# Graph attention layer, then gated recurrent message passing over a sparse adjacency

A Trainium2 kernel in raw Bass, and a series of changes to it. Each change is traced through the code, then its result is given.

The kernel handles N = 8192 nodes as 64 row tiles in NG = 16 groups of G = 4. In the first block ScalarE, TensorE and VectorE build the projected rows, and the GpSimd queue stores them in `wh_table`. VectorE then finds each row's neighbours: two go into the row's own slots, the others into a list of 128 slots shared by the tile, so every partition holds three slots per tile. The GpSimd queue gathers table rows into `rows_in` and adjacency values into `vals_in`, two parities deep; VectorE weighs them, TensorE sums them, and a second block repeats the gather from `g_table` and runs the recurrent gates, with a dense path if the `checks` overflow. Counting semaphores order the engines, and `link` makes VectorE wait for its own previous instruction.

## The inputs

The reference program's inputs, by name, type and shape:

~~~text
x: float32 [8192, 128]
adj: float32 [8192, 8192]
L0_gnn_weight: float32 [128, 128]
L0_gnn_att_weight: float32 [4, 64]
L1_gnn_W_msg: float32 [128, 128]
L1_gnn_b_msg: float32 [128]
L1_gnn_W_ih: float32 [384, 128]
L1_gnn_W_hh: float32 [384, 128]
L1_gnn_b_ih: float32 [384]
L1_gnn_b_hh: float32 [384]
~~~

## The kernel

This version passes the check below. Parts that the changes do not touch are left out, as marked.

~~~python
from contextlib import ExitStack
import numpy as np
import concourse.bass as bass
from concourse import mybir
F32 = mybir.dt.float32
BF16 = mybir.dt.bfloat16
I32 = mybir.dt.int32
ALU = mybir.AluOpType
ACT = mybir.ActivationFunctionType
AX = mybir.AxisListType
P = 128
N, D = 8192, 128
H = 4
F = D // H
T = N // P
G = 4
NG = T // G
ALPHA = 0.2
BIG = 9.0e15
EPS = 1e-5
SLOTS = 4
BITS = 14
IBITS = 10
WORDS = 592
HALF = WORDS // 2
LAST = N - (BITS - 1) * WORDS
CUT = (0, BITS // 2 * WORDS, N)
PIECE = CUT[1]
SEG = [(0, HALF // 2), (HALF // 2, HALF)]
CAND = 4 * 8
LEVELS = 3
K = 16
KR = K - 2
NEI0 = (127 + IBITS) * WORDS
W_DMAS = 4 + 2 * H + 9
TW = D + H
assert WORDS <= 1 << IBITS and BITS + IBITS <= 24 and WORDS == 2 * HALF and 0 < LAST <= WORDS
def gat_gru_kernel(nc, x, adj, weight, att, W_msg, b_msg, W_ih, W_hh, b_ih, b_hh, out):
    ctx = ExitStack()
    with ctx:
        def sb(name, shape, dt=F32):
            return ctx.enter_context(nc.sbuf_tensor(name, shape, dt))
        def sem(name):
            return ctx.enter_context(nc.semaphore(name))
        wh_table = nc.dram_tensor("wh_table", [N, TW], F32, kind="Internal").ap()
        g_table = nc.dram_tensor("g_table", [N, D], F32, kind="Internal").ap()
# ... lines 47 to 87 left out
        taken2 = sb("taken2", [P, G, LEVELS * CAND])
        nbr = sb("nbr", [P, G, K])
        first2 = sb("first2", [P, G, 2])
        send = sb("send", [P, G, K])
        rest = sb("rest", [P, G])
# ... lines 93 to 96 left out
        picked = sb("picked", [P, G, KR])
        edge_j = sb("edge_j", [P, G])
        idx = sb("idx", [P, G, 3], I32)
        row_f = sb("row_f", [P, G, 3])
        row_i = sb("row_i", [P, G, 3], I32)
# ... lines 102 to 110 left out
        valid = sb("valid", [P, 2, G, K])
        valid3 = sb("valid3", [P, 2, G, 3])
        sel = sb("sel", [P, 2, G, KR])
        own = sb("own", [P, 2, G, P])
        ownT = sb("ownT", [P, 2, G, P])
        rows_in = sb("rows_in", [P, 2, G, 3, TW])
        vals_in = sb("vals_in", [P, 2, G, 3])
        mask = sb("mask", [P, G, 3])
        cm = sb("cm", [P, G, 3, H + 1])
# ... lines 120 to 154 left out
        def carve(k, n=1):
            return arena[:, k * G * D:(k + n) * G * D]
# ... lines 157 to 165 left out
        w_raw = ownT[:].rearrange("p a g e -> p (a g e)")[:, 0:7 * D].rearrange("p (c d) -> p c d", c=7)
        start = rows_in[0:96].rearrange("p a g k c -> p (a g k c)")
        b_raw = start[:, 0:6 * D]
        b_all = start[:, 6 * D:11 * D]
        b_part = start[:, 11 * D:16 * D]
        b_hi = start[:, 16 * D:19 * D].bitcast(BF16)[:, 0:5 * D]
        b_lo = start[:, 19 * D:22 * D].bitcast(BF16)[:, 0:5 * D]
        h_buf = rows_in[:, :, :, 0, 0:D]
        gen = adj_in[:, 2, :]
        adj_row = adj_in[:, 0:2, :].rearrange("p s c -> p (s c)")[:, 0:N]
# ... lines 176 to 194 left out
        ps = ctx.enter_context(nc.psum_tensor("ps", [P, 8, 512], F32))
# ... lines 196 to 298 left out
        def tiles(t0, n=G):
            return bass.ds(t0, n)
        def tile_of(a, t):
            return a[:, bass.ds(t, 1), :].rearrange("p o d -> p (o d)")
# ... lines 303 to 313 left out
        with nc.Block() as block:
# ... lines 315 to 327 left out
                    sp.dma_start(b_raw[r:r + 1, 0:3 * D], b_ih.rearrange("(o d) -> o d", o=1)).then_inc(w_in, 16)
                    sp.dma_start(b_raw[r:r + 1, 3 * D:6 * D], b_hh.rearrange("(o d) -> o d", o=1)).then_inc(w_in, 16)
                    sp.dma_start(b_all[r:r + 1, 4 * D:5 * D], b_msg.rearrange("(o d) -> o d", o=1)).then_inc(w_in, 16)
                def load(tile, half, slot):
                    a, b = CUT[half], CUT[half + 1]
                    sp.dma_start(adj_in[:, slot, 0:b - a], adj[bass.ds(tile * P, P), a:b]).then_inc(adj_sem[slot], 16)
                for n in range(SLOTS):
                    load(n // 2, n % 2, n)
                with sp.Fori(0, T // 2 - 1) as i:
                    for n in range(SLOTS):
                        sp.wait_ge(ind_done, i * SLOTS + n + 1)
                        load(i * 2 + 2 + n // 2, n % 2, n)
            @block.gpsimd
            def _(pool):
                nc.gpsimd.iota(iota_i[:], [[1, WORDS]], base=0, channel_multiplier=0)
                nc.gpsimd.iota(pid_i[:], [[0, 1]], base=0, channel_multiplier=1).then_inc(iota_done, 1)
                def gather(par, s):
                    pool.wait_ge(idx_done, s + 1)
                    pool.sem_inc(passed_pool, 1)
                    for t in range(G):
                        for k in range(3):
                            nc.gpsimd.indirect_dma_start(
                                out=rows_in[:, par, t, k, :], out_offset=None, in_=wh_table,
                                in_offset=bass.IndirectOffsetOnAxis(ap=idx[:, t, k:k + 1], axis=0),
                                bounds_check=N - 1, oob_is_err=False,
                            ).then_inc(gathered[par], 16)
                            nc.gpsimd.indirect_dma_start(
                                out=vals_in[:, par, t, k:k + 1], out_offset=None, in_=adj_values,
                                in_offset=bass.IndirectOffsetOnAxis(ap=val_idx[:, t, k:k + 1], axis=0),
                                bounds_check=N * N - 1, oob_is_err=False,
                            ).then_inc(gathered[par], 16)
                def store(q, par):
                    pool.wait_ge(table_rows, q + 1)
                    pool.dma_start(wh_rows[:, tiles(q * G), :], t_buf[:, par]).then_inc(table_out[par], 16)
                with pool.Fori(0, NG // 2) as i:
                    store(i * 2, 0)
                    store(i * 2 + 1, 1)
                for par in range(2):
                    pool.wait_ge(table_out[par], 16 * (NG // 2))
                gather(0, 0)
                gather(1, 1)
                with pool.Fori(1, NG // 2) as i:
                    for par in range(2):
                        pool.wait_ge(agg_mm, i * 2 + par - 1)
                        gather(par, i * 2 + par)
            @block.scalar
            def _(act):
                act.wait_ge(var_done, 1)
                nc.scalar.activation(sd0[:], var0[:], ACT.Sqrt, bias=epsc[:, 0:1]).then_inc(sd_done, 1)
                def relu0(q, par):
                    act.wait_ge(ln0_done, 1)
                    if not isinstance(q, int) or q >= 2:
                        act.wait_ge(htr_done, q - 1)
                    for t in range(G):
                        ins = nc.scalar.activation(h_buf[:, par, t, :], tile_of(x1, q * G + t),
                                                   ACT.Relu, bias=nmr0[:, tiles(q * G + t, 1)], scale=rs0[:, tiles(q * G + t, 1)])
                    ins.then_inc(h_done, 1)
                def turned0(q, par):
                    act.wait_ge(htr_done, q + 1)
                    if not isinstance(q, int) or q >= 2:
                        act.wait_ge(wh_done, q - 1)
                    nc.scalar.activation(hT[:, par].rearrange("p g d -> p (g d)"), ps[:, (7, 4)[par], :], ACT.Identity,
                                         accum_out=hsum[:, bass.ds(q, 1)]).then_inc(hT_done, 1)
                def ahead0(i):
                    relu0(i * 2 + 1, 1)
                    turned0(i * 2, 0)
                    relu0(i * 2 + 2, 0)
                    turned0(i * 2 + 1, 1)
# ... lines 396 to 415 left out
                def h2_rows(s):
                    act.wait_ge(ln2_done, s + 1)
                    for t in range(G):
                        ins = nc.scalar.activation(h2[:, t, :],
                                                   tile_of(x1, s * G + t),
                                                   ACT.Relu, bias=nmr1[:, tiles(s * G + t, 1)], scale=rs1[:, tiles(s * G + t, 1)])
                    ins.then_inc(h2_done, 1)
                def h2_columns(s):
                    act.wait_ge(h2tr_mm, s + 1)
                    nc.scalar.copy(hT[:, 0], ps_tr).then_inc(h2T_done, 1)
                def message_out(s, par):
                    act.wait_ge(g_mm, s + 1)
                    if not isinstance(s, int) or s >= 2:
                        act.wait_ge(g_out[par], (s - par) * 8)
                    nc.scalar.copy(g_buf[:, par, :, 0:D], ps_tr).then_inc(g_copied, 1)
                    act.wait_ge(g_copied, s + 1)
                    act.dma_start(g_rows[:, tiles(s * G), :], g_buf[:, par, :, 0:D]).then_inc(g_out[par], 16)
                def spread(s):
                    act.wait_ge(pm_done, s + 1)
                    nc.scalar.copy(pm3[:, :, 0, :], pm[:])
                    nc.scalar.copy(pm3[:, :, 1, :], pm[:])
                    act.wait_ge(pm_mm, s + 1)
                    nc.scalar.copy(pm3[:, :, 2, :], ps_pm).then_inc(pm3_done, 1)
                def received(s):
                    act.wait_ge(recv_mm, s + 1)
                    nc.scalar.copy(recv[:], ps_recv).then_inc(recv_done, 1)
                def exps(s):
                    act.wait_ge(lg_done, s + 1)
                    nc.scalar.activation(ex[:], lg[:], ACT.Exp).then_inc(ex_done, 1)
                def deviation(s):
                    act.wait_ge(var2_done, s + 1)
                    nc.scalar.activation(sd[:], mv[:, :, 1], ACT.Sqrt, bias=epsc[:, 0:1]).then_inc(sd2_done, 1)
# ... lines 448 to 479 left out
            def _(pe):
# ... lines 481 to 489 left out
                def turn0(q, par):
                    pe.wait_ge(h_done, q + 1)
                    if not isinstance(q, int) or q >= 2:
                        pe.wait_ge(hT_done, q - 1)
                    for t in range(G):
                        ins = nc.tensor.transpose(ps[:, (7, 4)[par], t * P:(t + 1) * P], h_buf[:, par, t, :], ident[:])
                    ins.then_inc(htr_done, 1)
                def project(q, par):
                    pe.wait_ge(hT_done, q + 1)
                    if not isinstance(q, int) or q >= 2:
                        pe.wait_ge(table_rows, q - 1)
                    for t in range(G):
                        ins = nc.tensor.matmul(ps[:, (5, 2)[par] + t // 2, (t % 2) * (TW + H):(t % 2 + 1) * (TW + H)], hT[:, par, t, :], wx[:],
                                               start=True, stop=True)
                    ins.then_inc(wh_done, 1)
                def ahead0(i):
                    turn0(i * 2 + 1, 1)
                    project(i * 2, 0)
                    turn0(i * 2 + 2, 0)
                    project(i * 2 + 1, 1)
# ... lines 510 to 519 left out
                def pack(s, t):
# ... lines 521 to 524 left out
                    for u in range(2):
                        o = ps[:, (t % 2) * 2 + u, 0:HALF]
                        nc.tensor.matmul(o, idx_w[:], idx_r[:, u * HALF:(u + 1) * HALF], start=True, stop=False)
                        for b in range(BITS):
                            c0 = b * WORDS + u * HALF
                            w = min(HALF, N - c0)
                            ins = nc.tensor.matmul(o[:, 0:w], bit_w[:, b, :], ind[:, t % 2, c0:c0 + w],
                                                   start=False, stop=(b == BITS - 1))
                    ins.then_inc(pack_done, 1)
                def rest_logits(s, par, busy):
                    pe.wait_ge(crest_done, s + 1)
                    if busy:
                        pe.wait_ge(recv_done, s + 2)
                    for t in range(G):
                        ins = nc.tensor.matmul(ps_c[:, t].rearrange("p k c -> p (k c)"), ownT[:, par, t, :],
                                               cm_rest[:, t].rearrange("p k c -> p (k c)"), start=True, stop=True)
                    ins.then_inc(c_mm, 1)
                def list_places(s, busy):
                    pe.wait_ge(rest_done, s + 1)
                    if busy:
                        pe.wait_ge(pm3_done, s - 1)
                    nc.tensor.matmul(ps_off, tri[:], rest[:], start=True, stop=True).then_inc(off_done, 1)
                def maxima(s, par):
                    pe.wait_ge(pm_done, s + 1)
                    for t in range(G):
                        ins = nc.tensor.matmul(ps_pm[:, t, :], own[:, par, t, :], pm[:, t, :], start=True, stop=True)
                    ins.then_inc(pm_mm, 1)
                def send_lists(s, par):
                    pe.wait_ge(own_done, s + 1)
                    for t in range(G):
                        ins = nc.tensor.matmul(ps_recv[:, t, :], own[:, par, t, :], send[:, t, :], start=True, stop=True)
                    ins.then_inc(recv_mm, 1)
                def aggregate(s, par):
                    pe.wait_ge(weighted, s + 1)
                    for t in range(G):
                        o = ps[:, 5 + t // 2, (t % 2) * TW:(t % 2 + 1) * TW]
                        nc.tensor.matmul(o, ident[:], rows_in[:, par, t, 0, :], start=True, stop=False)
                        nc.tensor.matmul(o, ident[:], rows_in[:, par, t, 1, :], start=False, stop=False)
                        ins = nc.tensor.matmul(o, ownT[:, par, t, :], rows_in[:, par, t, 2, :], start=False, stop=True)
                    ins.then_inc(agg_mm, 1)
                def message_columns(s):
                    pe.wait_ge(h2_done, s + 1)
                    if not isinstance(s, int) or s >= 1:
                        pe.wait_ge(g_copied, s)
                    for t in range(G):
                        ins = nc.tensor.transpose(ps_tr[:, t, :], h2[:, t, :], ident[:])
                    ins.then_inc(h2tr_mm, 1)
                def message_rows(s):
                    pe.wait_ge(h2T_done, s + 1)
                    for t in range(G):
                        ins = nc.tensor.matmul(ps_tr[:, t, :], hT[:, 0, t, :], wT[:, 0, :], start=True, stop=True)
                    ins.then_inc(g_mm, 1)
# ... lines 577 to 602 left out
            def _(dve):
                V = nc.vector
                steps = [0]
                def link(ins):
                    steps[0] += 1
                    ins.then_inc(dve_step, 1)
                    dve.wait_ge(dve_step, steps[0])
                def restart():
                    dve.sem_clear(dve_step)
                    steps[0] = 0
# ... lines 613 to 639 left out
                for b in range(BITS):
                    V.tensor_scalar(bit_w[:, b, :], ident[:], -float(1 << (b + IBITS)), None, ALU.mult)
                for t in range(G):
                    V.tensor_copy(send[:, t, K - 1:K], pid1[:])
                    V.tensor_scalar(tile_row[:, t:t + 1], pid[:], float(t * P), None, ALU.add)
                    ins = V.memset(tile_low[:, t:t + 1], float(t * P - 1))
                ins.then_inc(const_done, 1)
                dve.wait_ge(w_in, W_DMAS * 16)
# ... lines 648 to 651 left out
                link(V.tensor_copy(b_rows[:], b_hi[:]))
                link(V.tensor_tensor(b_part[:], b_all[:], b_hi[:], ALU.subtract))
                link(V.tensor_copy(b_lo[:], b_part[:]))
                link(V.tensor_copy(b_rows[32:64, :], b_lo[32:64, :]))
                link(V.tensor_tensor(b_part[:], b_part[:], b_lo[:], ALU.subtract))
                link(V.tensor_copy(b_rows[64:96, :], b_part[64:96, :]))
                dve.wait_ge(x_in, 16)
# ... lines 659 to 662 left out
                link(V.tensor_tensor(mean0[:], st0[:, :, 1], st0[:, :, 4], ALU.add))
                link(V.tensor_tensor(half0[:], st0[:, :, 1], st0[:, :, 4], ALU.subtract))
                link(V.tensor_tensor(var0[:], st0[:, :, 2], st0[:, :, 5], ALU.add))
                link(V.tensor_tensor(half0[:], half0[:], half0[:], ALU.mult))
# ... lines 667 to 676 left out
                V.tensor_copy(wT[:, 0:4, :], ps[:, 6, :].rearrange("p (c d) -> p c d", c=4)).then_inc(wtr_out, 1)
                V.tensor_copy(wT[:, 4:7, :], ps[:, 7, 0:3 * D].rearrange("p (c d) -> p c d", c=3)).then_inc(wtr_out, 1)
                dve.wait_ge(wtr_done, 3)
                V.tensor_copy(wx[:, D:D + 2 * H], ps[:, 4, 0:2 * H]).then_inc(wtr_out, 1)
                def table(q, par):
                    dve.wait_ge(wh_done, q + 1)
                    if not isinstance(q, int):
                        dve.wait_ge(table_out[par], (q - par) * 8)
                    bank = (5, 2)[par]
                    v = ps[:, bank:bank + 2, 0:2 * (TW + H)].rearrange("p b (t c) -> p b t c", t=2)
                    V.tensor_copy(parent[:, tiles(q * G), :].rearrange("p (b t) h -> p b t h", b=2), v[:, :, :, TW:TW + H])
                    V.tensor_copy(child[:, tiles(q * G), :].rearrange("p (b t) h -> p b t h", b=2), v[:, :, :, D:TW])
                    V.tensor_copy(t_buf[:, par].rearrange("p (b t) c -> p b t c", b=2), v[:, :, :, 0:TW]) \
                        .then_inc(table_rows, 1)
                table(0, 0)
                table(1, 1)
                with dve.Fori(1, NG // 2) as i:
                    table(i * 2, 0)
                    table(i * 2 + 1, 1)
                dve.wait_ge(hT_done, NG)
                link(V.tensor_reduce(hbar[:], hsum[:], AX.X, ALU.add))
                V.tensor_scalar(hbar_b[:], hbar_b[:], hbar[:, 0:1], None, ALU.mult).then_inc(hbar_done, 1)
                dve.wait_ge(whbar_mm, 1)
                link(V.tensor_copy(whbar[:], ps[:, 5, 0:D]))
                link(V.memset(rows_in[:], 0.0))
                link(V.memset(vals_in[:], 0.0))
                restart()
                def search(s, t):
                    dve.wait_ge(pack_done, s * G + t + 1)
                    dve.sem_inc(passed_dve, 1)
                    for j in range(4):
                        a, b = SEG[j % 2]
                        ins = V.max(cand[:, t, j * 8:(j + 1) * 8], ps[:, (t % 2) * 2 + j // 2, a:b])
                    ins.then_inc(seg_done, 1)
                def decode(s):
                    dve.wait_ge(seg_done, s * G + G)
                    link(V.tensor_scalar(cand_i[:], cand[:], 0.0, None, ALU.max))
                    V.tensor_scalar(word_i[:], cand_i[:], (1 << IBITS) - 1, None, ALU.bitwise_and)
                    link(V.tensor_scalar(bits_i[:], cand_i[:], ((1 << BITS) - 1) << IBITS, None, ALU.bitwise_and))
                    link(V.tensor_copy(bits[:], bits_i[:]))
                    for n in range(LEVELS):
                        V.tensor_scalar(top[:].bitcast(I32), bits[:].bitcast(I32), 0x7F800000, None, ALU.bitwise_and)
                        link(V.tensor_scalar(expo[:], bits[:].bitcast(I32), 23, None, ALU.logical_shift_right))
                        V.scalar_tensor_tensor(out=taken[:, :, n * CAND:(n + 1) * CAND], in0=expo[:], scalar=float(WORDS),
                                               in1=word_i[:], op0=ALU.mult, op1=ALU.add)
                        link(V.tensor_tensor(bits[:], bits[:], top[:], ALU.subtract))
                    V.tensor_reduce(checks[:, 0, bass.ds(s, 1)], bits[:].rearrange("p g c -> p (g c)"), AX.X, ALU.max)
                    link(V.tensor_reduce(checks[:, 1, bass.ds(s, 1)], cand[:].rearrange("p g (s e) -> p (g s) e", e=8)[:, :, 7],
                                         AX.X, ALU.max))
                def list_neighbours(s, par):
                    for t in range(G):
                        ins = V.max(nbr[:, t, 0:8], taken[:, t, :])
                    link(ins)
                    for t in range(G):
                        ins = V.match_replace(out=taken2[:, t, :], in_to_replace=nbr[:, t, 0:8], in_values=taken[:, t, :], imm_value=0.0)
                    link(ins)
                    for t in range(G):
                        ins = V.max(nbr[:, t, 8:16], taken2[:, t, :])
                    link(ins)
                    V.tensor_scalar(valid[:, par], nbr[:], float(NEI0), None, ALU.is_ge)
                    V.tensor_scalar(send[:, :, 0:KR], nbr[:, :, 2:K], float(NEI0), 0.0, ALU.subtract, ALU.max)
                    link(V.tensor_scalar(first2[:], nbr[:, :, 0:2], float(NEI0), None, ALU.subtract))
                    V.tensor_reduce(checks[:, 2, bass.ds(s, 1)], nbr[:, :, K - 1], AX.X, ALU.max)
                    V.tensor_reduce(rest[:], valid[:, par, :, 2:K], AX.X, ALU.add).then_inc(rest_done, 1)
                def list_edges(s, par):
                    dve.wait_ge(off_done, s + 1)
                    link(V.tensor_copy(send[:, :, KR], ps_off))
                    link(V.tensor_tensor(list_end[:], rest[:], send[:, :, KR], ALU.add))
                    V.tensor_reduce(checks[:, 3, bass.ds(s, 1)], list_end[:], AX.X, ALU.max)
                    for t in range(G):
                        V.tensor_scalar(below[:, t, :], iota[:], send[:, t, KR:KR + 1], None, ALU.is_lt)
                    link(V.memset(place[:], 0.0))
                    for t in range(G):
                        ins = V.scalar_tensor_tensor(out=own[:, par, t, :], in0=iota[:], scalar=list_end[:, t:t + 1],
                                                     in1=below[:, t, :], op0=ALU.is_lt, op1=ALU.subtract)
                    ins.then_inc(own_done, 1)
                def edge_indices(s, par):
                    dve.wait_ge(recv_done, s + 1)
                    V.tensor_scalar(valid3[:, par, :, 2], recv[:, :, K - 1], 0.0, None, ALU.is_gt)
                    V.tensor_copy(valid3[:, par, :, 0:2], valid[:, par, :, 0:2])
                    link(V.tensor_scalar(place[:], recv[:, :, KR], -1.0, pid[:, 0:1], ALU.mult, ALU.add))
                    link(V.tensor_tensor(sel[:, par], iota[:, 0:KR].unsqueeze(1).to_broadcast([P, G, KR]),
                                         place[:].unsqueeze(2).to_broadcast([P, G, KR]), ALU.is_equal))
                    link(V.tensor_tensor(picked[:], sel[:, par], recv[:, :, 0:KR], ALU.mult))
                    V.tensor_copy(idx[:, :, 0:2], first2[:])
                    V.tensor_copy(row_f[:, :, 0], tile_row[:])
                    V.tensor_copy(row_f[:, :, 1], tile_row[:])
                    link(V.tensor_reduce(edge_j[:], picked[:], AX.X, ALU.add))
                    V.scalar_tensor_tensor(out=idx[:, :, 2], in0=valid3[:, par, :, 2], scalar=-1.0, in1=edge_j[:], op0=ALU.add, op1=ALU.add)
                    V.tensor_copy(edge_row[:, tiles(s * G)], recv[:, :, K - 1])
                    link(V.tensor_tensor(row_f[:, :, 2], recv[:, :, K - 1], tile_low[:], ALU.add))
                    link(V.tensor_scalar(row_f[:, :, 2], row_f[:, :, 2], 0.0, None, ALU.max))
                    V.tensor_copy(nbr_idx[:, tiles(s * G), :], idx[:])
                    V.tensor_scalar(tile_row[:], tile_row[:], float(G * P), None, ALU.add)
                    V.tensor_scalar(tile_low[:], tile_low[:], float(G * P), None, ALU.add)
                    link(V.tensor_copy(row_i[:], row_f[:]))
                    link(V.tensor_scalar(row_i[:], row_i[:], int(np.log2(N)), None, ALU.logical_shift_left))
                    V.tensor_tensor(val_idx[:], row_i[:], idx[:], ALU.bitwise_or).then_inc(idx_done, 1)
                    for t in range(G):
                        ins = V.tensor_scalar(ownT[:, par, t, :], iota1[:], recv[:, t, K - 1:K], None, ALU.is_equal)
                    link(ins)
                def child_logits(s, par):
                    dve.wait_ge(gathered[par], (s - par) * (3 * G * 2 * 8) + 3 * G * 2 * 16)
                    link(V.tensor_tensor(nbr_val[:, tiles(s * G), :], vals_in[:, par], valid3[:, par], ALU.mult))
                    link(V.tensor_scalar(mask[:], nbr_val[:, tiles(s * G), :], 0.0, None, ALU.is_gt))
                    V.tensor_tensor(cm[:, :, :, 0:H], rows_in[:, par, :, :, D:TW],
                                    mask[:].unsqueeze(3).to_broadcast([P, G, 3, H]), ALU.mult)
                    link(V.tensor_copy(cm[:, :, :, H], mask[:]))
                    V.tensor_tensor(cm_rest[:], sel[:, par].unsqueeze(3).to_broadcast([P, G, KR, H + 1]),
                                    cm[:, :, 2, :].unsqueeze(2).to_broadcast([P, G, KR, H + 1]), ALU.mult) \
                        .then_inc(crest_done, 1)
                def row_maximum(s, par):
                    dve.wait_ge(c_mm, s + 1)
# ... lines 790 to 795 left out
                    V.tensor_copy(pm[:, :, 0:H], parent[:, tiles(s * G), :])
                    link(V.tensor_reduce(cmax[:], logit_c[:].rearrange("p g k h -> p g h k"), AX.X, ALU.max))
                    link(V.tensor_tensor(smax[:], cmax[:], pm[:, :, 0:H], ALU.add))
                    V.scalar_tensor_tensor(out=pm[:, :, H:2 * H], in0=smax[:], scalar=ALPHA, in1=smax[:],
                                           op0=ALU.mult, op1=ALU.max).then_inc(pm_done, 1)
                def edge_logits(s, par):
                    dve.wait_ge(pm3_done, s + 1)
                    lgv = lg[:].rearrange("p (g k) h -> p g k h", g=G)
                    link(V.tensor_tensor(lgv, rows_in[:, par, :, :, D:TW], pm3[:, :, :, 0:H], ALU.add))
                    link(V.scalar_tensor_tensor(out=lg2[:], in0=lg[:], scalar=ALPHA, in1=lg[:], op0=ALU.mult, op1=ALU.max))
                    link(V.tensor_tensor(lgv, lg2[:].rearrange("p (g k) h -> p g k h", g=G), pm3[:, :, :, H:2 * H], ALU.subtract))
                    V.tensor_scalar(lg[:], lg[:], 0.0, None, ALU.min).then_inc(lg_done, 1)
                def weigh(s, par):
                    dve.wait_ge(ex_done, s + 1)
                    r = rows_in[:, par].rearrange("p g k c -> p (g k) c")
                    link(V.tensor_tensor(r[:, :, D:TW], ex[:],
                                         mask[:].rearrange("p g k -> p (g k)").unsqueeze(2).to_broadcast([P, 3 * G, H]), ALU.mult))
                    rf = r[:, :, 0:D].rearrange("p e (h f) -> p e h f", h=H)
                    V.tensor_tensor(rf, rf, r[:, :, D:TW].unsqueeze(3).to_broadcast([P, 3 * G, H, F]), ALU.mult) \
                        .then_inc(weighted, 1)
                def add_first(s):
                    dve.wait_ge(agg_mm, s + 1)
                    agg = ps[:, 5:7, 0:2 * TW].rearrange("p b (t c) -> p b t c", t=2)
                    link(V.tensor_scalar(zsafe[:].rearrange("p (b t) h -> p b t h", b=2), agg[:, :, :, D:TW], 0.5, None, ALU.max))
                    V.tensor_scalar(none[:].rearrange("p (b t) -> p b t", b=2), agg[:, :, :, D], 0.5, None, ALU.is_lt)
                    link(V.reciprocal(rz[:], zsafe[:]))
# ... lines 822 to 837 left out
                def finish_norm(s):
                    dve.wait_ge(sd2_done, s + 1)
                    link(V.reciprocal(rs1[:, tiles(s * G)], sd[:]))
                    V.scalar_tensor_tensor(out=nmr1[:, tiles(s * G)], in0=mv[:, :, 0], scalar=-1.0, in1=rs1[:, tiles(s * G)], op0=ALU.mult, op1=ALU.mult) \
                        .then_inc(ln2_done, 1)
# ... lines 843 to 872 left out
                schedule(dve, body)
                V.tensor_reduce(over[:, 4:5], empty[:], AX.X, ALU.max)
                link(V.tensor_reduce(over[:, 0:4], checks[:], AX.X, ALU.max))
                for n, bound in enumerate((0.5, float(1 << IBITS), float(NEI0), P + 0.5, PIECE + 0.5)):
                    ins = V.tensor_scalar(over[:, 5 + n:6 + n], over[:, n:n + 1], bound, None, ALU.is_ge)
                link(ins)
                V.tensor_reduce(over1[:], over[:, 5:10], AX.X, ALU.max).then_inc(over_done, 1)
                dve.wait_ge(over_mm, 1)
                link(V.tensor_reduce(over_f[:], ps[0:1, 0, 0:P], AX.X, ALU.max))
                link(V.tensor_copy(over_i[:], over_f[:]))
                restart()
        with nc.Block() as block:
# ... lines 885 to 898 left out
                        sp.wait_ge(gen_final, i + 1)
                        sp.dma_start(out[bass.ds(i * P, P), :], gen_out).then_inc(gen_stored, 16)
                    sp.wait_ge(gen_stored, 16 * T)
                with sp.Else():
                    with sp.Fori(0, NG // 2) as i:
                        for par in range(2):
                            sp.wait_ge(fin_done, i * 2 + par + 1)
                            sp.dma_start(out_rows[:, tiles((i * 2 + par) * G), :], fin[:, par]).then_inc(out_done[par], 16)
                    for par in range(2):
                        sp.wait_ge(out_done[par], 16 * (NG // 2))
            @block.gpsimd
            def _(pool):
                general = pool.value_load(over_i[0:1, 0:1], min_val=0, max_val=1)
                with pool.If(general > 0):
                    pool.sem_inc(passed_pool, 1)
                with pool.Else():
                    def gather(q, par):
                        pool.wait_ge(idx2_done, q + 1)
                        pool.sem_inc(passed_pool, 1)
                        for t in range(G):
                            for k in range(3):
                                nc.gpsimd.indirect_dma_start(
                                    out=rows_in[:, par, t, k, 0:D], out_offset=None, in_=g_table,
                                    in_offset=bass.IndirectOffsetOnAxis(ap=idx2[:, par, t, k:k + 1], axis=0),
                                    bounds_check=N - 1, oob_is_err=False,
                                ).then_inc(gathered2[par], 16)
                    for par in range(2):
                        pool.wait_ge(g_out[par], 16 * (NG // 2))
                    gather(0, 0)
                    gather(1, 1)
                    with pool.Fori(1, NG // 2) as i:
                        for par in range(2):
                            pool.wait_ge(agg2_mm, i * 2 + par - 1)
                            gather(i * 2 + par, par)
            @block.vector
            def _(dve):
                V = nc.vector
                steps = [0]
                def link(ins):
                    steps[0] += 1
                    ins.then_inc(dve_step, 1)
                    dve.wait_ge(dve_step, steps[0])
                def restart():
                    dve.sem_clear(dve_step)
                    steps[0] = 0
                def column(a, i):
                    return a[:, bass.ds(i, 1), :].rearrange("p o h -> p (o h)")
                def stage(b):
                    V.tensor_copy(gen_block, adj_row[:, bass.ds(b * P, P)]).then_inc(block_done, 1)
                general = dve.value_load(over_i[0:1, 0:1], min_val=0, max_val=1)
                with dve.If(general > 0):
                    dve.sem_inc(gen_tile, 1)
                    dve.sem_inc(gen_store_free, 1)
                    with dve.Fori(0, T) as i:
# ... lines 953 to 957 left out
                        with dve.Fori(0, T) as b:
# ... lines 959 to 962 left out
                            for h in range(H):
                                ins = V.scalar_tensor_tensor(out=gen_max[:, h, :], in0=gen_pen, scalar=child[:, bass.ds(b, 1), h],
                                                             in1=gen_max[:, h, :], op0=ALU.add, op1=ALU.max)
                            link(ins)
                            restart()
                        V.memset(over[:], 0.0).then_inc(max_step, 1)
                        dve.wait_ge(max_mm, i + 1)
                        link(V.tensor_reduce(cmax[:, 0, :], ps[:, 1, :].rearrange("p (h j) -> p h j", h=H), AX.X, ALU.max))
                        V.tensor_copy(pm[:, 0, 0:H], column(parent, i))
                        link(V.tensor_tensor(smax[:, 0, :], cmax[:, 0, :], column(parent, i), ALU.add))
                        link(V.scalar_tensor_tensor(out=pm[:, 0, H:2 * H], in0=smax[:, 0, :], scalar=ALPHA, in1=smax[:, 0, :],
                                                    op0=ALU.mult, op1=ALU.max))
                        link(V.tensor_scalar(gen_cols, pm[:, 0, :].unsqueeze(2).to_broadcast([P, 2 * H, P]), 1.0, None, ALU.mult))
                        V.memset(over[:], 0.0).then_inc(cols_done, 1)
# ... lines 977 to 980 left out
                        with dve.Fori(0, T) as b:
# ... lines 982 to 986 left out
                            link(ins)
                            link(V.scalar_tensor_tensor(out=gen_lg, in0=gen_lg, scalar=ALPHA, in1=gen_lg, op0=ALU.mult, op1=ALU.max))
                            link(V.tensor_tensor(gen_lg, gen_lg, gen_pm[:, H:2 * H, :], ALU.subtract))
                            V.tensor_scalar(gen_lg, gen_lg, 0.0, None, ALU.min).then_inc(gen_lg_done, 1)
                            dve.wait_ge(gen_ex_done, i * T + b + 1)
# ... lines 992 to 995 left out
                            restart()
                        link(V.tensor_scalar(zsafe[:, 0, :], gen_acc[:, D:TW], 0.5, None, ALU.max))
                        V.tensor_scalar(none[:, 0:1], gen_acc[:, D:D + 1], 0.5, None, ALU.is_lt)
                        link(V.reciprocal(rz[:, 0, :], zsafe[:, 0, :]))
# ... lines 1000 to 1011 left out
                    with dve.Fori(0, T) as i:
# ... lines 1013 to 1029 left out
                        dve.wait_ge(gen_n_done, i + 1)
                        link(V.tensor_tensor(gen_u, gen_h, gen_n, ALU.subtract))
                        V.tensor_tensor(gen_pen, gen_n, tile_of(x1, i), ALU.add)
                        link(V.scalar_tensor_tensor(out=gen_u, in0=gen_rz[:, D:2 * D], scalar=1.0, in1=gen_u, op0=ALU.add, op1=ALU.mult))
# ... lines 1034 to 1040 left out
                with dve.Else():
                    def indices(q, par):
                        V.tensor_copy(idx2[:, par], nbr_idx[:, tiles(q * G), :]).then_inc(idx2_done, 1)
                    def prepare(q, par):
                        dve.wait_ge(gathered2[par], (q - par) * (3 * G * 8) + 3 * G * 16)
                        for t in range(G):
                            V.tensor_scalar(ownT[:, par, t, :], iota1[:], edge_row[:, tiles(q * G + t, 1)], None, ALU.is_equal)
                        r = rows_in[:, par].rearrange("p g k c -> p (g k) c")[:, :, 0:D]
                        V.tensor_tensor(r, r, nbr_val[:, tiles(q * G), :].rearrange("p g k -> p (g k)").unsqueeze(2)
                                        .to_broadcast([P, 3 * G, D]), ALU.mult).then_inc(weighted2, 1)
                    def gates(q, par):
                        i_n, h_n = ps[:, 0:G, 2 * D:3 * D], ps[:, 0:G, 3 * D:4 * D]
                        dve.wait_ge(rz_done, q + 1)
                        V.scalar_tensor_tensor(out=rh[:], in0=rzt[:, :, 0:D], scalar=1.0, in1=h_n, op0=ALU.add, op1=ALU.mult) \
                            .then_inc(dve_step, 1)
                        dve.wait_ge(dve_step, q * 4 + 1)
                        V.scalar_tensor_tensor(out=rh[:], in0=rh[:], scalar=0.5, in1=i_n, op0=ALU.mult, op1=ALU.add) \
                            .then_inc(rh_done, 1)
                    def finish(q, par):
                        dve.wait_ge(n_done, q + 1)
                        V.tensor_tensor(rh[:], h2r[:, par], nt[:], ALU.subtract).then_inc(dve_step, 1)
                        V.tensor_tensor(nt[:], nt[:], x1[:, tiles(q * G), :], ALU.add)
                        dve.wait_ge(dve_step, q * 4 + 2)
# ... lines 1064 to 1074 left out
                    def body(q, par, more, idx_more):
                        if idx_more:
                            indices(q + 2, par)
                        if more:
                            prepare(q + 1, 1 - par)
                        gates(q, par)
                        finish(q, par)
                    body(0, 0, True, True)
                    body(1, 1, True, True)
                    with dve.Fori(1, NG // 2 - 1) as i:
                        body(i * 2, 0, True, True)
                        body(i * 2 + 1, 1, True, True)
                    body(NG - 2, 0, True, False)
                    body(NG - 1, 1, False, False)
            @block.scalar
            def _(act):
# ... lines 1091 to 1122 left out
                with act.Else():
                    def normed(q, par):
                        if not isinstance(q, int) or q >= 2:
                            act.wait_ge(fin_done, q - 1)
                        for t in range(G):
                            ins = nc.scalar.activation(h2r[:, par, t, :], tile_of(x1, q * G + t), ACT.Relu,
                                                       bias=nmr1[:, tiles(q * G + t, 1)], scale=rs1[:, tiles(q * G + t, 1)])
                        ins.then_inc(h2r_done, 1)
# ... lines 1131 to 1149 left out
                    body(NG - 2, 0)
                    body(NG - 1, 1, False)
            @block.tensor
            def _(pe):
                general = pe.value_load(over_i[0:1, 0:1], min_val=0, max_val=1)
                def turn(n):
                    pe.wait_ge(block_done, n + 1)
                    nc.tensor.transpose(ps[:, 0, 0:P], gen_block, ident[:]).then_inc(turned, 1)
                with pe.If(general > 0):
# ... lines 1159 to 1185 left out
                    with pe.Fori(0, T) as i:
# ... lines 1187 to 1191 left out
                        pe.wait_ge(gen_h_done, i + (T + 1))
                        nc.tensor.matmul(ps[:, 7, 0:D], ones_b[:], b_rows[:, 4 * D:5 * D], start=True, stop=False)
                        nc.tensor.matmul(ps[:, 7, 0:D], ident[:], gen_acc[:, 0:D], start=False, stop=True)
                        nc.tensor.transpose(ps[:, 6, 0:P], gen_h, ident[:]).then_inc(gen_tr, 1)
# ... lines 1196 to 1202 left out
                        nc.tensor.matmul(o[:, 0:3 * D], gen_rows[:, 1, :], wT[:, 1:4, :].rearrange("p c d -> p (c d)"),
                                         start=False, stop=True).then_inc(gen_gates, 1)
                with pe.Else():
                    def body(q, par):
# ... lines 1207 to 1237 left out
_INS = ['x', 'adj', 'L0_gnn_weight', 'L0_gnn_att_weight', 'L1_gnn_W_msg', 'L1_gnn_b_msg', 'L1_gnn_W_ih', 'L1_gnn_W_hh',
        'L1_gnn_b_ih', 'L1_gnn_b_hh']
def kernel(**inputs):
# ... lines 1241 to 1246 left out
    for name in _INS:
        a = _np.ascontiguousarray(inputs[name])
        arrays[f"in_{name}"] = a
        args[name] = nc.dram_tensor(f"in_{name}", a.shape, _mybir.dt.from_np(a.dtype), kind="ExternalInput").ap()
    out = nc.dram_tensor("out_0", (N, D), F32, kind="ExternalOutput").ap()
# ... lines 1252 to 1257 left out
~~~

## The check

Each version is built for the chip and then run in the instruction-level simulator with its race detector on. The run must end, and the outputs must be finite and agree with the reference within bounds. A version can fail by a data race (a PSUM bank conflict among them), a semaphore race, a deadlock, NaN or inf, wrong values, a read of memory that it has not written, or a refusal by the build. The simulator fills memory that was never written with NaN and refuses most reads of bytes that still belong to an earlier tile.

## Change 1, to the kernel above

~~~diff
--- before.py
+++ after.py
@@ -698,8 +698,6 @@
                 V.tensor_scalar(hbar_b[:], hbar_b[:], hbar[:, 0:1], None, ALU.mult).then_inc(hbar_done, 1)
                 dve.wait_ge(whbar_mm, 1)
                 link(V.tensor_copy(whbar[:], ps[:, 5, 0:D]))
-                link(V.memset(rows_in[:], 0.0))
-                link(V.memset(vals_in[:], 0.0))
                 restart()
                 def search(s, t):
                     dve.wait_ge(pack_done, s * G + t + 1)
~~~

The change drops the two linked memsets that zero `rows_in` and `vals_in` before `search` and the gathers start. Two things are to be checked: whether every element of `rows_in` and `vals_in` that `child_logits` and `weigh` read holds a written, finite value even where a gather skips an index, and whether the first `gather` into `rows_in` is still ordered after the last read of `h_buf`.

`first2` is `nbr` minus `NEI0` = 137 * 592 = 81104, with no clamp. A candidate with no bit left has `expo` 0, so `taken` is `word_i`, at most 1023; a row with fewer than two neighbours gets an `idx` of -80081 or lower. A list slot without an owner has `valid3` 0 and `edge_j` 0, so `idx[:, :, 2]` is -1. The OR with `row_i` keeps the sign bit, `val_idx` is negative, and `oob_is_err=False` skips the entry. The deleted memset was what filled such elements of `vals_in`, so they keep NaN.

`gathered[0]` still reaches 24 * 16 = 384, and `child_logits` first multiplies `vals_in[:, par]` by `valid3[:, par]`; NaN times 0 is NaN. Skipped rows of `rows_in` are read two instructions later, so `vals_in` is met first.

For `h_buf`, the last `store` needs `table_rows` 16, hence `wh_done`, `hT_done` and `htr_done` 16. Pool waits for 128 on each `table_out` before `gather(0, 0)`. That order holds, but `vals_in` already holds NaN.

Verdict: it produces NaN or inf.

Result: the version produced NaN or inf.

~~~text
NonfiniteError: vals_in has 515 nan elements, 33.52864583333333%
~~~

## Change 2, to the kernel above

~~~diff
--- before.py
+++ after.py
@@ -349,12 +349,10 @@
                             nc.gpsimd.indirect_dma_start(
                                 out=rows_in[:, par, t, k, :], out_offset=None, in_=wh_table,
                                 in_offset=bass.IndirectOffsetOnAxis(ap=idx[:, t, k:k + 1], axis=0),
-                                bounds_check=N - 1, oob_is_err=False,
                             ).then_inc(gathered[par], 16)
                             nc.gpsimd.indirect_dma_start(
                                 out=vals_in[:, par, t, k:k + 1], out_offset=None, in_=adj_values,
                                 in_offset=bass.IndirectOffsetOnAxis(ap=val_idx[:, t, k:k + 1], axis=0),
-                                bounds_check=N * N - 1, oob_is_err=False,
                             ).then_inc(gathered[par], 16)
                 def store(q, par):
                     pool.wait_ge(table_rows, q + 1)
@@ -698,8 +696,6 @@
                 V.tensor_scalar(hbar_b[:], hbar_b[:], hbar[:, 0:1], None, ALU.mult).then_inc(hbar_done, 1)
                 dve.wait_ge(whbar_mm, 1)
                 link(V.tensor_copy(whbar[:], ps[:, 5, 0:D]))
-                link(V.memset(rows_in[:], 0.0))
-                link(V.memset(vals_in[:], 0.0))
                 restart()
                 def search(s, t):
                     dve.wait_ge(pack_done, s * G + t + 1)
@@ -735,7 +731,7 @@
                     link(ins)
                     V.tensor_scalar(valid[:, par], nbr[:], float(NEI0), None, ALU.is_ge)
                     V.tensor_scalar(send[:, :, 0:KR], nbr[:, :, 2:K], float(NEI0), 0.0, ALU.subtract, ALU.max)
-                    link(V.tensor_scalar(first2[:], nbr[:, :, 0:2], float(NEI0), None, ALU.subtract))
+                    link(V.tensor_scalar(first2[:], nbr[:, :, 0:2], float(NEI0), 0.0, ALU.subtract, ALU.max))
                     V.tensor_reduce(checks[:, 2, bass.ds(s, 1)], nbr[:, :, K - 1], AX.X, ALU.max)
                     V.tensor_reduce(rest[:], valid[:, par, :, 2:K], AX.X, ALU.add).then_inc(rest_done, 1)
                 def list_edges(s, par):
@@ -762,7 +758,7 @@
                     V.tensor_copy(row_f[:, :, 0], tile_row[:])
                     V.tensor_copy(row_f[:, :, 1], tile_row[:])
                     link(V.tensor_reduce(edge_j[:], picked[:], AX.X, ALU.add))
-                    V.scalar_tensor_tensor(out=idx[:, :, 2], in0=valid3[:, par, :, 2], scalar=-1.0, in1=edge_j[:], op0=ALU.add, op1=ALU.add)
+                    V.tensor_copy(idx[:, :, 2], edge_j[:])
                     V.tensor_copy(edge_row[:, tiles(s * G)], recv[:, :, K - 1])
                     link(V.tensor_tensor(row_f[:, :, 2], recv[:, :, K - 1], tile_low[:], ALU.add))
                     link(V.tensor_scalar(row_f[:, :, 2], row_f[:, :, 2], 0.0, None, ALU.max))
@@ -920,7 +916,6 @@
                                 nc.gpsimd.indirect_dma_start(
                                     out=rows_in[:, par, t, k, 0:D], out_offset=None, in_=g_table,
                                     in_offset=bass.IndirectOffsetOnAxis(ap=idx2[:, par, t, k:k + 1], axis=0),
-                                    bounds_check=N - 1, oob_is_err=False,
                                 ).then_inc(gathered2[par], 16)
                     for par in range(2):
                         pool.wait_ge(g_out[par], 16 * (NG // 2))
~~~

The change removes the bounds arguments from all three gathers and the memsets of `rows_in` and `vals_in`, clamps `first2` at zero and copies `edge_j` straight into `idx[:, :, 2]`. Two things are to be checked: whether every entry of `idx`, `val_idx` and `idx2` lies inside the table it addresses, and whether slots without a neighbour get zero weight from `valid3` and `mask` over finite rows.

`first2` and `send[:, :, 0:KR]` are `nbr` minus 81104, clamped at 0. A set bit b of word w gives b * 592 + w; for b = 13, u = 1 the pack starts at column 7992 and takes `w = min(HALF, N - c0)` = 200 words, and 8191 is the largest. An empty candidate gives 0. An unowned list slot has a zero column in `own`, so `recv` and `edge_j` are 0. Rows come from `tile_row`, or from `recv[:, :, K - 1]` plus `tile_low`, at most 128 + 8063 = 8191. Shifted by 13 and ORed, `val_idx` ends at 67108863 = N * N - 1. `idx2` copies `nbr_idx`, a copy of `idx`. Every entry is inside its table.

Each gather therefore writes all 128 partitions, and `child_logits` waits for 24 * 16 = 384 on `gathered[par]` per group. `valid` compares `nbr` itself with `NEI0`, and `valid3[:, par, :, 2]` tests `recv` above 0, so a missing slot has `valid3` 0, `nbr_val` 0 and `mask` 0. `weigh` and `prepare` multiply finite rows by zero.

Verdict: it passes the check.

Result: the version passed the check.

## Change 3, to the kernel above

~~~diff
--- before.py
+++ after.py
@@ -762,7 +762,7 @@
                     V.tensor_copy(row_f[:, :, 0], tile_row[:])
                     V.tensor_copy(row_f[:, :, 1], tile_row[:])
                     link(V.tensor_reduce(edge_j[:], picked[:], AX.X, ALU.add))
-                    V.scalar_tensor_tensor(out=idx[:, :, 2], in0=valid3[:, par, :, 2], scalar=-1.0, in1=edge_j[:], op0=ALU.add, op1=ALU.add)
+                    V.tensor_copy(idx[:, :, 2], edge_j[:])
                     V.tensor_copy(edge_row[:, tiles(s * G)], recv[:, :, K - 1])
                     link(V.tensor_tensor(row_f[:, :, 2], recv[:, :, K - 1], tile_low[:], ALU.add))
                     link(V.tensor_scalar(row_f[:, :, 2], row_f[:, :, 2], 0.0, None, ALU.max))
~~~

The change fills `idx[:, :, 2]` with a plain copy of `edge_j`, where the kernel added `valid3[:, par, :, 2]` minus one. Two things are to be checked: whether the row and value fetched for a slot without an edge are cancelled by `valid3` and `mask` in both passes, and whether `val_idx`, built from that index and `row_i`, stays inside `adj_values`.

For a slot with an edge, `valid3` is 1 and the old sum 1 - 1 + `edge_j` equals the copy. For a slot past every `list_end`, both terms of `own` are 0, so `recv` is 0; `sel` may match on partitions 0 to 13, but `picked` is a product with 0 and `edge_j` is 0. The slot now fetches row 0 of `wh_table`, stored before any gather. `valid3[:, par, :, 2]` tests `recv[:, :, K - 1]` above 0, so `nbr_val` and `mask` are 0. `weigh` multiplies the row by `ex` times 0, and `prepare` multiplies row 0 of `g_table` by the same `nbr_val`. Both passes cancel it.

In that slot `row_f[:, :, 2]` is `tile_low` alone, from -1 to 63 * 128 - 1 = 8063, and the maximum with 0 removes the -1. Shifted left by 13 and ORed with 0, `val_idx` lies between 0 and 8063 * 8192, below N * N. Slots 0 and 1 may still be negative, but `bounds_check` and the zeroed buffers cover them as they stand.

Verdict: it passes the check.

Result: the version passed the check.

## Change 4, on top of change 2

~~~diff
--- before.py
+++ after.py
@@ -696,6 +696,8 @@
                 V.tensor_scalar(hbar_b[:], hbar_b[:], hbar[:, 0:1], None, ALU.mult).then_inc(hbar_done, 1)
                 dve.wait_ge(whbar_mm, 1)
                 link(V.tensor_copy(whbar[:], ps[:, 5, 0:D]))
+                link(V.memset(rows_in[:], 0.0))
+                link(V.memset(vals_in[:], 0.0))
                 restart()
                 def search(s, t):
                     dve.wait_ge(pack_done, s * G + t + 1)
~~~

The change puts back the two linked memsets that zero `rows_in` and `vals_in` after the copy into `whbar`, and leaves the gathers without bounds arguments. Two things are to be checked: whether both memsets complete before the first `gather` writes those buffers, and whether every earlier reader of bytes in `rows_in`, among them `turn0` through `h_buf`, has finished when the memset runs.

Both memsets go through `link`: each posts one to `dve_step`, and VectorE waits for that count before its next instruction. `gather(0, 0)` waits for `idx_done` 1, posted by the `val_idx` instruction of `edge_indices`, which VectorE reaches only after `restart()`. Both memsets have thus completed before the first gather. The gathers then overwrite the zeros in full: the clamp keeps `idx[:, :, 0:2]` within 0 to 8191, `edge_j` is 0 or one list entry clamped in `send`, and rows stop at 8191, so `val_idx` stays below N * N.

`turn0` reads `h_buf` and posts `htr_done` on the last of four transposes. `turned0` waits for `htr_done` at `q + 1` and then posts `hT_done`. Before the memsets VectorE executes `dve.wait_ge(hT_done, NG)`, so 16 groups have been turned; the Trainium skill's page "TensorE: Matmul & The Clock Gate" states that matmuls, transposes among them, complete in program order. The earlier reads through `b_all`, `b_hi`, `b_part` and `b_lo` are VectorE's own and linked. No reader is pending.

Verdict: it passes the check.

Result: the version passed the check.

## Change 5, to the kernel above

~~~diff
--- before.py
+++ after.py
@@ -735,7 +735,7 @@
                     link(ins)
                     V.tensor_scalar(valid[:, par], nbr[:], float(NEI0), None, ALU.is_ge)
                     V.tensor_scalar(send[:, :, 0:KR], nbr[:, :, 2:K], float(NEI0), 0.0, ALU.subtract, ALU.max)
-                    link(V.tensor_scalar(first2[:], nbr[:, :, 0:2], float(NEI0), None, ALU.subtract))
+                    link(V.tensor_scalar(first2[:], nbr[:, :, 0:2], float(NEI0), 0.0, ALU.subtract, ALU.max))
                     V.tensor_reduce(checks[:, 2, bass.ds(s, 1)], nbr[:, :, K - 1], AX.X, ALU.max)
                     V.tensor_reduce(rest[:], valid[:, par, :, 2:K], AX.X, ALU.add).then_inc(rest_done, 1)
                 def list_edges(s, par):
~~~

The change clamps `first2` at zero, so that a missing neighbour in the first two slots yields index zero where it yielded a negative one. Two things are to be checked: whether `val_idx`, built from the clamped `idx` and `row_i`, stays inside `adj_values`, and whether `valid`, `nbr_val` and `mask` give the rows fetched for missing neighbours zero weight in both passes.

`idx[:, :, 0:2]` copies `first2`. A missing neighbour has `nbr` at most 1023, so subtracting 81104 and taking the maximum with 0 gives 0; a real one gives a column up to 8191, as before the clamp. `row_f` for these slots is `tile_row`, which starts at `pid` + t * 128 and grows by 512 per group, ending at 8191. Shifted by 13 and ORed with the column, `val_idx` is at most 8191 * 8192 + 8191 = N * N - 1. Slot 2 without an edge still has -1, which the OR leaves at -1; `bounds_check` skips it, and the slot keeps the zeros of the linked memset or an earlier group's finite data.

`valid` is `nbr` compared with `NEI0`, computed from `nbr` and not from `first2`, so the clamp does not alter it. `valid3[:, par, :, 0:2]` copies it, and a missing slot gets `nbr_val` = value * 0 = 0 and `mask` 0. `weigh` multiplies the finite row 0 of `wh_table` by `ex` times 0, and `prepare` multiplies row 0 of `g_table` by `nbr_val` 0. Neither pass gives it weight.

Verdict: it passes the check.

Result: the version passed the check.

## Change 6, on top of change 2

~~~diff
--- before.py
+++ after.py
@@ -349,10 +349,12 @@
                             nc.gpsimd.indirect_dma_start(
                                 out=rows_in[:, par, t, k, :], out_offset=None, in_=wh_table,
                                 in_offset=bass.IndirectOffsetOnAxis(ap=idx[:, t, k:k + 1], axis=0),
+                                bounds_check=N - 1, oob_is_err=False,
                             ).then_inc(gathered[par], 16)
                             nc.gpsimd.indirect_dma_start(
                                 out=vals_in[:, par, t, k:k + 1], out_offset=None, in_=adj_values,
                                 in_offset=bass.IndirectOffsetOnAxis(ap=val_idx[:, t, k:k + 1], axis=0),
+                                bounds_check=N * N - 1, oob_is_err=False,
                             ).then_inc(gathered[par], 16)
                 def store(q, par):
                     pool.wait_ge(table_rows, q + 1)
~~~

The change restores the bounds arguments on the gathers from `wh_table` and `adj_values`, while the gather from `g_table` stays without them and the memsets stay absent. Two things are to be checked: whether every `idx` and `val_idx` falls within its bound, so that `rows_in` and `vals_in` are written in full before `child_logits`, and whether every `idx2` lies inside `g_table`.

`idx[:, :, 0:2]` comes from `first2`, whose maximum with 0 turns an empty candidate, at most 1023 - 81104, into 0; a real column ends at 7992 + 199 = 8191. `idx[:, :, 2]` is `edge_j`, one entry of the clamped `send` or 0 for a slot nobody owns. All lie within `N - 1`. The rows in `row_f` run from 0, by the maximum on slot 2, to 8191, so `val_idx` ends at 8191 * 8192 + 8191, exactly `N * N - 1`. The bounds skip nothing. Each group's 24 gathers write all partitions of `rows_in[:, par]` and `vals_in[:, par]`, and `child_logits` waits for all 24 * 16 = 384 counts, so absent memsets leave no byte unwritten there.

`edge_indices` copies `idx` into `nbr_idx`, and `indices` copies that into `idx2` without arithmetic. `g_table` has N = 8192 rows, and the values are the same 0 to 8191. The gather without bounds arguments stays inside, and a missing slot's row 0 meets `nbr_val` 0 in `prepare`.

Verdict: it passes the check.

Result: the version passed the check.

## Change 7, on top of change 6

~~~diff
--- before.py
+++ after.py
@@ -349,7 +349,6 @@
                             nc.gpsimd.indirect_dma_start(
                                 out=rows_in[:, par, t, k, :], out_offset=None, in_=wh_table,
                                 in_offset=bass.IndirectOffsetOnAxis(ap=idx[:, t, k:k + 1], axis=0),
-                                bounds_check=N - 1, oob_is_err=False,
                             ).then_inc(gathered[par], 16)
                             nc.gpsimd.indirect_dma_start(
                                 out=vals_in[:, par, t, k:k + 1], out_offset=None, in_=adj_values,
@@ -918,6 +917,7 @@
                                 nc.gpsimd.indirect_dma_start(
                                     out=rows_in[:, par, t, k, 0:D], out_offset=None, in_=g_table,
                                     in_offset=bass.IndirectOffsetOnAxis(ap=idx2[:, par, t, k:k + 1], axis=0),
+                                    bounds_check=N - 1, oob_is_err=False,
                                 ).then_inc(gathered2[par], 16)
                     for par in range(2):
                         pool.wait_ge(g_out[par], 16 * (NG // 2))
~~~

The change takes the bounds arguments off the gather from `wh_table` and puts them on the gather from `g_table`; the gather from `adj_values` keeps its own. Two things are to be checked: whether every `idx` used on `wh_table` lies between zero and `N - 1`, and whether the gather by `idx2` delivers every row of `rows_in` that `prepare` multiplies by a nonzero `nbr_val`.

`first2` ends in `0.0, ALU.subtract, ALU.max`, so `idx[:, :, 0:2]` cannot be negative; the largest column is 13 * 592 + 296 + 199 = 8191. `idx[:, :, 2]` is `edge_j`: `sel` picks one `recv` entry, clamped in `send`, and an unowned slot sums zeros. Every `idx` is between 0 and `N - 1`, so the gather without bounds arguments stays in `wh_table`. `val_idx` is a row of at most 8191 shifted by 13 and ORed with that column, so its bound skips nothing and `vals_in` is written in full.

`idx2` holds those same values through `nbr_idx`, so the new `bounds_check=N - 1` on `g_table` lets every entry pass. A group issues 12 gathers, and `prepare` waits on `gathered2[par]` for 12 * 16 = 192 at q = 0 and 2 * 96 + 192 = 384 at q = 2, the full counts. Every row with a nonzero `nbr_val` has landed; a missing slot holds row 0 times 0.

Verdict: it passes the check.

Result: the version passed the check.

## Change 8, on top of change 6

~~~diff
--- before.py
+++ after.py
@@ -733,7 +733,7 @@
                     link(ins)
                     V.tensor_scalar(valid[:, par], nbr[:], float(NEI0), None, ALU.is_ge)
                     V.tensor_scalar(send[:, :, 0:KR], nbr[:, :, 2:K], float(NEI0), 0.0, ALU.subtract, ALU.max)
-                    link(V.tensor_scalar(first2[:], nbr[:, :, 0:2], float(NEI0), 0.0, ALU.subtract, ALU.max))
+                    link(V.tensor_scalar(first2[:], nbr[:, :, 0:2], float(NEI0), None, ALU.subtract))
                     V.tensor_reduce(checks[:, 2, bass.ds(s, 1)], nbr[:, :, K - 1], AX.X, ALU.max)
                     V.tensor_reduce(rest[:], valid[:, par, :, 2:K], AX.X, ALU.add).then_inc(rest_done, 1)
                 def list_edges(s, par):
~~~

The change removes the clamp at zero from `first2`, with the memsets still absent and only the gathers from `wh_table` and `adj_values` carrying bounds arguments. Two things are to be checked: whether every `idx2`, copied from `nbr_idx`, lies inside `g_table`, and whether all of `rows_in` and `vals_in` that `child_logits` reads has been written with finite values when a neighbour is missing.

`first2` is now `nbr` minus 81104 alone. In a row with fewer than two neighbours an empty candidate has `expo` 0, so `nbr` is at most 1023 and `idx` is -80081 or lower. `edge_indices` copies it into `nbr_idx`, `indices` into `idx2`, and the gather from `g_table` has no bounds arguments: those entries lie outside the table. That fault belongs to the second block.

The first block reads earlier. The gather into `vals_in` uses `val_idx`, which is `row_i` OR `idx`; the sign bit survives, and `bounds_check=N * N - 1, oob_is_err=False` skips the entry. No memset fills `vals_in` in the version it starts from, so the element keeps the NaN of memory never written. The 24 gathers still post 384 to `gathered[0]`. `child_logits` passes its wait, and its first instruction multiplies `vals_in[:, par]` by `valid3[:, par]`; 0 times NaN is NaN. The skipped rows of `rows_in` are read two instructions later, and `idx2` only in the next block, so `vals_in` is met first.

Verdict: it produces NaN or inf.

Result: the version produced NaN or inf.

~~~text
NonfiniteError: vals_in has 296 nan elements, 19.270833333333336%
~~~
